# A change to a kernel

A Trainium2 kernel in Tile. Each change is traced through the code before it is run; then its result is given, and at the end why.

## The inputs

From the reference program:

~~~python
kernel_name = 'mk_conv_preact_d2_conv_nhwc128_61e03d'
~~~

The reference program's inputs, by name, type and shape:

~~~text
x: float32 [32, 56, 56, 128]
L0_conv_rpb_table: float32 [169, 4]
L0_conv_w_qkv: float32 [384, 128]
L0_conv_w_proj: float32 [128, 128]
L0_conv_b_proj: float32 [128]
L1_conv_w0: float32 [128, 128, 32]
L1_conv_w1: float32 [128, 128, 32]
L1_conv_W1: float32 [128, 512]
L1_conv_b1: float32 [512]
L1_conv_W2: float32 [512, 128]
L1_conv_b2: float32 [128]
~~~

## The kernel

This version passes the check below.

~~~python
from contextlib import ExitStack
import numpy as np
import concourse.bass as bass
import concourse.tile as tile
from concourse import mybir
from concourse.masks import make_identity
from concourse._compat import with_exitstack
F32 = mybir.dt.float32
AF = mybir.ActivationFunctionType
ALU = mybir.AluOpType
AX = mybir.AxisListType
P = 128
S = 56
C = 128
WS = 7
SS = 3
SE = S + SS
NH = 4
HD = C // NH
WT = WS * WS
NWR = S // WS
RT = WS * S
NT = S * S
NM = 32
FF = 512
NF = FF // P
TC = 2 * S
NCH = NT // TC
NG = NT // (8 * S)
GT = 8 * S
NL = 4 * S
JP = 64
HB = 512
HALVES = (slice(0, P // 2), slice(P // 2, P))
SQRT_S = float(np.sqrt(float(S)))
QS = HD ** (-0.5)
FF_GROUPS = (3 * P,) * 7 + (7 * JP,)
PW = JP + WT
CONV_BEGIN = NWR // 2 + 1
@with_exitstack
def swin_fourier_kernel(
    ctx: ExitStack,
    tc: tile.TileContext,
    x: bass.AP,
    rpb_rev: bass.AP,
    w_qkv_t: bass.AP,
    w_proj_t: bass.AP,
    b_proj: bass.AP,
    w0: bass.AP,
    w1: bass.AP,
    W1: bass.AP,
    b1: bass.AP,
    W2: bass.AP,
    b2: bass.AP,
    shift_mask: bass.AP,
    group_avg: bass.AP,
    dct: bass.AP,
    idct_w: bass.AP,
    idct_h: bass.AP,
    out: bass.AP,
):
    nc = tc.nc
    NB = x.shape[0]
    const = ctx.enter_context(tc.tile_pool(name="const", bufs=1))
    big = ctx.enter_context(tc.tile_pool(name="big", bufs=1))
    work = ctx.enter_context(tc.tile_pool(name="work", bufs=2))
    small = ctx.enter_context(tc.tile_pool(name="small", bufs=4))
    psum = ctx.enter_context(tc.tile_pool(name="psum", bufs=2, space=bass.MemoryType.PSUM))
    dram = ctx.enter_context(tc.tile_pool(name="dram", bufs=2, space=bass.MemoryType.DRAM))
    def bank(tag, bufs):
        return psum.tile([P, HB], F32, tag=tag, name=tag, bufs=bufs)
    def attn_bank():
        return bank("pa", 4)
    def conv_bank():
        return bank("pc", 4)
    def chunks_of(t, b, n0, n1):
        tok = t[b].rearrange("h w c -> (h w) c")
        wrap = (S - SS) // 2
        if n0 < wrap:
            e = min(n1, wrap)
            part = tok[SS * S + n0 * TC : SS * S + e * TC].rearrange("(n p) c -> p n c", p=TC)
            yield n0, e, slice(0, TC), part
        if n0 <= wrap < n1:
            yield wrap, wrap + 1, slice(0, S), t[b, S - 1].unsqueeze(1)
            yield wrap, wrap + 1, slice(S, TC), t[b, 0].unsqueeze(1)
        if n1 > wrap + 1:
            a = max(n0, wrap + 1)
            t0 = (2 * a + SS) % S * S
            part = tok[t0 : t0 + (n1 - a) * TC].rearrange("(n p) c -> p n c", p=TC)
            yield a, n1, slice(0, TC), part
    def load_image(b):
        t = big.tile([TC, NCH, C], F32, tag="xl", name="xl", bufs=2)
        h = NCH // 2
        for n0, n1 in ((0, h), (h, NCH)):
            for a, e, p, src in chunks_of(x, b, n0, n1):
                nc.sync.dma_start(t[p, a:e], src)
        return t
    xls = {0: load_image(0)}
    FIRST = ("gavg", "wqkv", "bproj")
    def const_load(shape, src, name):
        t = const.tile(shape, F32, tag=name, name=name)
        (nc.scalar if name in FIRST else nc.sync).dma_start(t, src)
        return t
    ident = const.tile([P, P], F32, tag="ident", name="ident")
    make_identity(nc, ident)
    ident_x = const.tile([TC, 2, SE], F32, tag="ident_x", name="ident_x")
    for r in range(2):
        nc.vector.tensor_copy(ident_x[:, r, :S], ident[:TC, r * S : (r + 1) * S])
        nc.vector.tensor_copy(ident_x[:, r, S:], ident[:TC, r * S : r * S + SS])
    gavg = const_load([P, P], group_avg, "gavg")
    wqkv = const_load([P, 3 * C], w_qkv_t, "wqkv")
    wproj = const_load([P, C], w_proj_t, "wproj")
    bproj = const_load([TC, C], b_proj.partition_broadcast(TC), "bproj")
    rpb = work.tile([P, 4, C], F32, tag="zT", name="rpb", bufs=4).rearrange("p n c -> p (n c)")
    rpb = rpb[:, : NH * WT].rearrange("p (h y x) -> p h y x", h=NH, y=WS)
    nc.vector.memset(rpb, 0.0)
    span = 2 * WS - 1
    with nc.allow_non_contiguous_dma(reason="relative position bias, once"):
        cols = work.tile([P, 4, C], F32, tag="zT", name="rpb_cols", bufs=4).rearrange("p n c -> p (n c)")
        cols = cols[:WS, : NH * span * WS].rearrange("p (h y x) -> p h y x", h=NH, y=span)
        for ix in range(WS):
            src = bass.AP(
                rpb_rev.tensor, rpb_rev.offset + WS - 1 - ix, [[span, NH * span], [1, WS]]
            )
            (nc.scalar if ix % 2 else nc.sync).dma_start(
                cols[ix : ix + 1].rearrange("p h y x -> p (h y) x"), src.unsqueeze(0)
            )
        for iy in range(WS):
            nc.sync.dma_start(
                rpb[iy * WS : (iy + 1) * WS], cols[:, :, WS - 1 - iy : span - iy]
            )
    nc.sync.dma_start(rpb[JP : JP + WT], rpb[0:WT])
    mask_sb = const.tile([P, 2, 2, WT], F32, tag="mask", name="mask")
    nc.vector.memset(mask_sb, 0.0)
    for hh in range(2):
        rows = slice(hh * JP, hh * JP + WT)
        for k, src in enumerate((shift_mask[:, 0, 0:WT], shift_mask[:, 2, JP : JP + WT])):
            nc.sync.dma_start(mask_sb[rows, :, k], src.rearrange("r p j -> p r j"))
    NP = NWR // 2
    bm = const.tile([P, 2, 2, NP, 2, WT], F32, tag="bm", name="bm")
    nc.gpsimd.memset(bm, 0.0)
    rpb_f = rpb.rearrange("p (t u) y x -> p t u (y x)", u=2)
    for r in range(2):
        for t in range(2):
            for half in range(2):
                rows = slice(half * JP, half * JP + WT)
                for k, p0, p1 in ((0, 0, NP - half), (1, NP - half, NP)):
                    for p in range(p0, p1):
                        nc.vector.tensor_tensor(
                            bm[rows, r, t, p],
                            rpb_f[rows, t],
                            mask_sb[rows, r, k].unsqueeze(1).to_broadcast([WT, 2, WT]),
                            ALU.add,
                        )
    dct_w = const_load([TC, 2 * NM], dct, "dct_w")
    dct_h = const.tile([TC, 2 * NM], F32, tag="dct_h", name="dct_h")
    for r in range(0, TC, S):
        nc.sync.dma_start(dct_h[r : r + S - SS], dct[r + SS : r + S])
        nc.sync.dma_start(dct_h[r + S - SS : r + S], dct[r : r + SS])
    idctw = const.tile([P, 2 * S], F32, tag="idctw", name="idctw")
    idcth = const.tile([P, S, 2], F32, tag="idcth", name="idcth")
    with nc.allow_non_contiguous_dma(reason="constant, once"):
        for blk in range(8):
            li = blk // 4
            ls = slice(blk * NM // 2, (blk + 1) * NM // 2)
            modes = slice(blk // 2 * NM + blk % 2, (blk // 2 + 1) * NM, 2)
            nc.sync.dma_start(idctw[ls], idct_w[modes, li * 2 * S : (li + 1) * 2 * S])
            src = idct_h.rearrange("p (h r) -> p h r", r=4)[modes, :, 2 * li : 2 * li + 2]
            nc.sync.dma_start(idcth[ls, : S - SS], src[:, SS:])
            nc.sync.dma_start(idcth[ls, S - SS :], src[:, :SS])
    idcth = idcth.rearrange("p h r -> p (h r)")
    w1sb = const_load([P, NM, C], w1, "w1sb")
    w0sb = const_load([P, NM, C], w0, "w0sb")
    wff1 = const_load([P, FF], W1, "wff1")
    b1sb = const_load([P, NF], b1.rearrange("(f p) -> p f", p=P), "b1sb")
    wff2 = const_load([P, NF, C], W2.rearrange("(f p) o -> p f o", p=P), "wff2")
    b2sb = const_load([P, C], b2.partition_broadcast(P), "b2sb")
    mhalf = const.tile([P, 1], F32, tag="mhalf", name="mhalf")
    nc.gpsimd.memset(mhalf, -0.5)
    gmean = const.tile([TC, P], F32, tag="gmean", name="gmean")
    nc.gpsimd.memset(gmean, 1.0 / (4 * NT))
    k_sb = [big.tile([P, 2, NWR, WT], F32, tag=f"k{i}", name=f"k{i}") for i in range(2)]
    heads = const.tile([P, 2], F32, tag="heads", name="heads")
    nc.vector.memset(heads, 0.0)
    for h in range(NH):
        nc.vector.memset(heads[h * HD : (h + 1) * HD, h % 2 : h % 2 + 1], 1.0)
    q_sb, v_sb, a_sb = [], [], []
    for i in range(2):
        q_sb.append(big.tile([P, RT + JP - WT], F32, tag=f"q{i}", name=f"q{i}"))
        nc.gpsimd.memset(q_sb[i], 0.0)
    for i in range(3):
        v_sb.append(big.tile([P, NWR // 2, C], F32, tag=f"v{i}", name=f"v{i}"))
    for i in range(2):
        a_sb.append(big.tile([P, NH, NP, JP], F32, tag=f"a{i}", name=f"a{i}"))
        nc.gpsimd.memset(a_sb[i], 0.0)
    class Image:
        pass
    def image_begin(b):
        im = Image()
        im.b = b
        im.x = xls.pop(b) if b in xls else load_image(b)
        im.xw, im.aT = {}, {}
        im.st = small.tile([P, NWR, 6], F32, tag="st0", name="st0", bufs=2)
        im.part = small.tile([TC, 2, C // 4, NWR], F32, tag="part", name="part", bufs=1)
        im.scr = dram.tile([S, S, C], F32, tag="scr", name="scr", bufs=3)
        return im
    def image_group(im, i):
        pt = attn_bank()
        pt4 = pt[:, : 8 * S].rearrange("p (j r s) -> p j r s", r=8, s=WS)
        for c in range(4):
            nc.tensor.transpose(
                pt4[:, :, 2 * c : 2 * c + 2],
                im.x[:, WS * i // 2 + c],
                ident_x[:, :, SS:].rearrange("p r (j s) -> p j r s", s=WS),
            )
        mine = pt4[:, :, i % 2 : i % 2 + WS].rearrange("p j r s -> p j (r s)")
        im.xw[i] = big.tile([P, RT + JP - WT], F32, tag="xw", name="xw", bufs=10)
        nc.gpsimd.memset(im.xw[i][:, RT:], 0.0)
        xw = im.xw[i][:, :RT]
        nc.scalar.copy(xw.rearrange("p (j t) -> p j t", t=WT), mine)
        nc.vector.bn_stats(im.st[:, i], xw)
        n0, n1 = WS * i // 2, WS * (i + 1) // 2
        piece = im.x[:, n0:n1]
        nc.gpsimd.tensor_tensor(
            piece, piece, bproj.unsqueeze(1).to_broadcast([TC, n1 - n0, C]), ALU.add
        )
    def image_norm(im):
        mv = small.tile([P, 2], F32, tag="mv", name="mv")
        nc.vector.bn_aggr(mv, im.st)
        yield
        pg = attn_bank()
        nc.tensor.matmul(pg[:, 0:1], lhsT=gavg, rhs=mv[:, 0:1], start=True, stop=True)
        gm = small.tile([P, 1], F32, tag="gm", name="gm")
        nc.vector.tensor_copy(gm, pg[:, 0:1])
        nc.vector.tensor_scalar(im.xw[0][:, RT : RT + 1], gm, -1.0, None, ALU.mult)
        d = small.tile([P, 1], F32, tag="d", name="d")
        nc.vector.tensor_tensor(d, mv[:, 0:1], gm, ALU.subtract)
        e = small.tile([P, 1], F32, tag="e", name="e")
        nc.vector.scalar_tensor_tensor(
            out=e, in0=d, scalar=d, in1=mv[:, 1:2], op0=ALU.mult, op1=ALU.add
        )
        yield
        pv = attn_bank()
        nc.tensor.matmul(pv[:, 0:1], lhsT=gavg, rhs=e, start=True, stop=True)
        ve = small.tile([P, 1], F32, tag="ve", name="ve")
        nc.vector.tensor_scalar(ve, pv[:, 0:1], 1e-5, None, ALU.add)
        rstd = small.tile([P, 1], F32, tag="rstd0", name="rstd0")
        nc.gpsimd.tensor_tensor(rstd, ve, mhalf, ALU.pow)
        nb = small.tile([P, 1], F32, tag="nb0", name="nb0")
        nc.vector.scalar_tensor_tensor(
            out=nb, in0=gm, scalar=-1.0, in1=rstd, op0=ALU.mult, op1=ALU.mult
        )
        im.w = work.tile([P, 3 * C], F32, tag="wn", name="wn")
        yield
        nc.scalar.mul(im.w, wqkv, rstd)
        pb = attn_bank()
        nc.tensor.matmul(pb[:, 0:1], lhsT=wqkv[:, 2 * C :], rhs=nb, start=True, stop=True)
        im.bias = small.tile([P, 5], F32, tag="bqkv", name="bqkv")
        nc.vector.tensor_copy(im.bias[:, 2:3], pb[:, 0:1])
        yield
    def attn_qk(im, i, r, first):
        n = RT if i else RT + 1
        q, k, src = q_sb[r % 2], k_sb[r % 2], im.xw[i][:, :n]
        pq = attn_bank()
        nc.tensor.matmul(pq[:, :n], lhsT=im.w[:, 0:C], rhs=src, start=True, stop=True)
        if i == 0:
            nc.scalar.mul(im.bias[:, 0:1], pq[:, RT:n], QS)
        nc.scalar.activation(
            q[:, :RT], pq[:, :RT], AF.Identity, bias=im.bias[:, 0:1], scale=QS
        )
        pk = attn_bank()
        nc.tensor.matmul(pk[:, :n], lhsT=im.w[:, C : 2 * C], rhs=src, start=True, stop=True)
        if i == 0:
            for u in range(2):
                nc.scalar.mul(im.bias[:, 3 + u : 4 + u], pk[:, RT:n], heads[:, u : u + 1])
        pk3 = pk[:, :RT].rearrange("p (w j) -> p w j", j=WT)
        nc.scalar.activation(
            k[:, 0], pk3, AF.Identity, bias=im.bias[:, 3:4], scale=heads[:, 0:1]
        )
        if first:
            nc.scalar.activation(
                k[:, 1], pk3, AF.Identity, bias=im.bias[:, 4:5], scale=heads[:, 1:2]
            )
        else:
            nc.vector.tensor_scalar(
                k[:, 1], pk3, heads[:, 1:2], im.bias[:, 4:5], ALU.mult, ALU.add
            )
    def attn_v(im, i, r):
        pv = attn_bank()
        for w in (0, 2, 1, 3, 4, 6, 5, 7):
            hs = HALVES[w // 2 % 2]
            j = w // 4 * 2 + w % 2
            nc.tensor.matmul(
                pv[hs, j * C : (j + 1) * C],
                lhsT=im.xw[i][:, w * WT : w * WT + JP],
                rhs=im.w[:, 2 * C : 3 * C],
                start=True,
                stop=True,
            )
        nc.scalar.copy(v_sb[r % 3].rearrange("j p c -> j (p c)"), pv)
    def attn_scores(im, i, r):
        q, k, a = q_sb[r % 2], k_sb[r % 2], a_sb[r % 2]
        ps = [attn_bank(), attn_bank()]
        for pr in range(NP):
            for hp in range(2):
                cs = HALVES[hp]
                for e in range(2):
                    w = 2 * pr + e
                    nc.tensor.matmul(
                        ps[hp][HALVES[e], pr * 2 * WT : (pr + 1) * 2 * WT],
                        lhsT=q[cs, w * WT : w * WT + JP],
                        rhs=k[cs, :, w],
                        start=True,
                        stop=True,
                    )
        for hp in range(2):
            nc.vector.tensor_tensor(
                a[:, 2 * hp : 2 * hp + 2, :, 0:WT].rearrange("p u w j -> p w u j"),
                ps[hp][:, :RT].rearrange("p (w u j) -> p w u j", u=2, j=WT),
                bm[:, i // (NWR - 1), hp],
                ALU.add,
            )
    def attn_max(r):
        a3 = a_sb[r % 2].rearrange("p t w j -> p (t w) j")[:, :, 0:WT]
        mx = small.tile([P, 2 * NWR], F32, tag="mx", name="mx")
        nc.vector.tensor_reduce(mx, a3, axis=AX.X, op=ALU.max)
        nc.gpsimd.tensor_tensor(
            a3, a3, mx.unsqueeze(2).to_broadcast([P, 2 * NWR, WT]), ALU.subtract
        )
    def attn_exp(r):
        a3 = a_sb[r % 2].rearrange("p t w j -> p (t w) j")[:, :, 0:WT]
        nc.scalar.activation(a3, a3, AF.Exp)
    def attn_divide(r):
        a3 = a_sb[r % 2].rearrange("p t w j -> p (t w) j")[:, :, 0:WT]
        sm = small.tile([P, 2 * NWR], F32, tag="sm", name="sm")
        nc.vector.tensor_reduce(sm, a3, axis=AX.X, op=ALU.add)
        rs = small.tile([P, 2 * NWR], F32, tag="rs", name="rs")
        nc.vector.reciprocal(rs, sm)
        nc.gpsimd.tensor_tensor(
            a3, a3, rs.unsqueeze(2).to_broadcast([P, 2 * NWR, WT]), ALU.mult
        )
    def attn_transpose(im, i, r):
        a = a_sb[r % 2]
        im.aT[i] = []
        for hf in range(2):
            pt = attn_bank()
            for h in range(NH):
                nc.tensor.transpose(
                    pt[:PW, h * P : h * P + PW],
                    a[:PW, h, 2 * hf : 2 * hf + 2].rearrange("p w j -> p (w j)")[:, :PW],
                    ident[:PW, :PW],
                )
            aT = work.tile([P, 4, P], F32, tag="aT", name="aT", bufs=4)
            src = pt[:PW].rearrange("p (m x) -> p m x", x=P)[:, :, :PW]
            if hf:
                nc.scalar.copy(aT[:PW, :, :PW], src)
            else:
                nc.vector.tensor_copy(aT[:PW, :, :PW], src)
            im.aT[i].append(aT)
    def attn_values(im, i, r):
        v = v_sb[r % 3]
        po = [attn_bank(), attn_bank()]
        HALF = RT // 2
        po4 = [p[:, :HALF].rearrange("p (r n s) -> p n r s", r=WS, s=WS) for p in po]
        for f in range(2):
            for e in range(2):
                for h in range(NH):
                    for u in range(2):
                        ks = slice(u * JP, u * JP + WT)
                        nc.tensor.matmul(
                            po4[u][h * HD : (h + 1) * HD, 2 * f + e],
                            lhsT=v[ks, 2 * f + e, h * HD : (h + 1) * HD],
                            rhs=im.aT[i][f][ks, h, e * JP : e * JP + WT],
                            start=True,
                            stop=True,
                        )
        if i % 2 == 0:
            im.oT = work.tile([P, 2 * RT], F32, tag="oT", name="oT", bufs=1)
        oT = im.oT
        oTr = oT[:, i % 2 * RT : (i % 2 + 1) * RT].rearrange("p (r x) -> p r x", x=S)
        for u in range(2):
            src = po[u][:, :HALF].rearrange("p (r f x) -> p r f x", r=WS, f=2)
            x0 = SS + u * 2 * WS
            if not u:
                dst = bass.AP(
                    oTr.tensor, oTr[:, :, x0:].offset, [oTr.ap[0], [S, WS], [4 * WS, 2], [1, 2 * WS]]
                )
                parts = [(dst, src)]
            else:
                n = S - 4 * WS - x0
                parts = [
                    (oTr[:, :, x0 : x0 + 2 * WS], src[:, :, 0]),
                    (oTr[:, :, S - n : S], src[:, :, 1, :n]),
                    (oTr[:, :, 0:SS], src[:, :, 1, n:]),
                ]
            for d, f in parts:
                if u:
                    nc.vector.tensor_scalar(d, f, im.bias[:, 2:3], None, ALU.add)
                else:
                    nc.scalar.activation(d, f, AF.Identity, bias=im.bias[:, 2:3])
    def attn_project(im, i):
        oT = im.oT
        n0, n1 = WS * i // 2, WS * (i + 1) // 2
        base = i // 2 * WS
        pp = attn_bank()
        for n in range(n0, n1):
            nc.tensor.matmul(
                pp[:TC, (n - n0) * C : (n - n0 + 1) * C],
                lhsT=oT[:, (n - base) * TC : (n - base + 1) * TC],
                rhs=wproj,
                start=True,
                stop=True,
            )
        piece = im.x[:, n0:n1]
        nc.vector.tensor_tensor(
            piece,
            pp[:TC, : (n1 - n0) * C].rearrange("p (n c) -> p n c", c=C),
            piece,
            ALU.add,
        )
        nc.sync.dma_start(
            im.scr[2 * n0 : 2 * n1].rearrange("(n r) w c -> (r w) n c", r=2), piece
        )
    def attn_sums(im, i):
        n0, n1 = WS * i // 2, WS * (i + 1) // 2
        piece = im.x[:, n0:n1]
        nc.vector.tensor_reduce(
            im.part[:, 0, :, i],
            piece.rearrange("p n (g c) -> p g n c", c=4),
            axis=AX.XY,
            op=ALU.add,
        )
        yield
        sq = work.tile([TC, 4, C], F32, tag="z", name="sq", bufs=3)[:, : n1 - n0]
        nc.scalar.activation(sq, piece, AF.Square)
        nc.vector.tensor_reduce(
            im.part[:, 1, :, i],
            sq.rearrange("p n (g c) -> p g n c", c=4),
            axis=AX.XY,
            op=ALU.add,
        )
        yield
    def fourier_stats(im):
        tot = small.tile([TC, 2, C // 4], F32, tag="tot", name="tot")
        nc.vector.tensor_reduce(
            tot.rearrange("p k g -> p (k g)"),
            im.part.rearrange("p k g i -> p (k g) i"),
            axis=AX.X,
            op=ALU.add,
        )
        yield
        pg = attn_bank()
        nc.tensor.matmul(
            pg[:, : C // 2],
            lhsT=gmean,
            rhs=tot.rearrange("p k g -> p (k g)"),
            start=True,
            stop=True,
        )
        own = small.tile([P, 2, C // 4], F32, tag="own", name="own", bufs=1)
        nc.vector.scalar_tensor_tensor(
            out=own,
            in0=pg[:, : C // 2].rearrange("p (k g) -> p k g", k=2),
            scalar=4.0,
            in1=gavg.rearrange("p (g c) -> p g c", c=4)[:, :, 0]
            .unsqueeze(1)
            .to_broadcast([P, 2, C // 4]),
            op0=ALU.mult,
            op1=ALU.mult,
        )
        ms = small.tile([P, 2], F32, tag="ms", name="ms")
        nc.vector.tensor_reduce(ms, own, axis=AX.X, op=ALU.add)
        nm2 = small.tile([P, 1], F32, tag="nm2", name="nm2")
        nc.vector.scalar_tensor_tensor(
            out=nm2, in0=ms[:, 0:1], scalar=-1.0, in1=ms[:, 0:1], op0=ALU.mult, op1=ALU.mult
        )
        ve = small.tile([P, 1], F32, tag="ve1", name="ve1")
        nc.vector.scalar_tensor_tensor(
            out=ve, in0=nm2, scalar=1e-5, in1=ms[:, 1:2], op0=ALU.add, op1=ALU.add
        )
        rstd = small.tile([P, 1], F32, tag="rstd1", name="rstd1")
        nc.gpsimd.tensor_tensor(rstd, ve, mhalf, ALU.pow)
        shift = small.tile([P, 1], F32, tag="shift", name="shift")
        nc.vector.scalar_tensor_tensor(
            out=shift, in0=ms[:, 0:1], scalar=-SQRT_S, in1=rstd, op0=ALU.mult, op1=ALU.mult
        )
        im.rstd, im.shift = rstd, shift
        im.zT, im.zscr = {}, {}
        yield
    CH = 7
    def transform(im, width, g):
        if g == 0:
            y = big.tile([P, NM * S + JP - S], F32, tag="y", name="y", bufs=2)
            nc.gpsimd.memset(y[:, NM * S :], 0.0)
            if width:
                im.yw = y
            else:
                im.yh = y
        y = im.yw if width else im.yh
        if width:
            tok = im.x[:, CH * g : CH * (g + 1)]
        else:
            tok = im.cols.pop(g)
        dct_sb = dct_w if width else dct_h
        py = conv_bank()
        for c in range(CH):
            for hs in HALVES:
                nc.tensor.matmul(
                    py[hs, c * 2 * NM : (c + 1) * 2 * NM],
                    lhsT=tok[:, c, hs],
                    rhs=dct_sb,
                    start=True,
                    stop=True,
                )
        y = y[:, : NM * S].rearrange("p (k s) -> p k s", s=S)
        nc.scalar.mul(
            y[:, :, 2 * CH * g : 2 * CH * (g + 1)].rearrange("p k (n r) -> p k n r", r=2),
            py[:, : 2 * CH * NM].rearrange("p (n k r) -> p k n r", k=NM, r=2),
            im.rstd,
        )
        if g == NCH // CH - 1:
            nc.scalar.activation(y[:, 0], y[:, 0], AF.Identity, bias=im.shift)
    def load_columns(im, g):
        t = work.tile([TC, CH, C], F32, tag="htok", name="htok", bufs=2)
        src = im.scr.rearrange("h (n r) c -> r h n c", r=2)
        for r in range(2):
            nc.sync.dma_start(t[r * S : (r + 1) * S], src[r, :, CH * g : CH * (g + 1)])
        im.cols[g] = t
    def mix(im, width, g):
        y, wmix = (im.yw, w0sb) if width else (im.yh, w1sb)
        if g == 0:
            im.zscr[width] = dram.tile([S, 2, NM // 2, C], F32, tag="zscr", name="zscr", bufs=3)
        pz = conv_bank()
        for c in range(4):
            for u in range(2):
                k = 8 * g + 2 * c + u
                nc.tensor.matmul(
                    pz[u * JP : (u + 1) * JP, c * C : (c + 1) * C],
                    lhsT=y[:, k * S : k * S + JP],
                    rhs=wmix[:, k],
                    start=True,
                    stop=True,
                )
        z = work.tile([P, 4, C], F32, tag="z", name="z", bufs=3)
        nc.scalar.copy(z.rearrange("p k c -> p (k c)"), pz)
        for u in range(2):
            nc.sync.dma_start(
                im.zscr[width][:, u, 4 * g : 4 * g + 4], z[u * JP : u * JP + S]
            )
    LINES = [(l, min(16, S - l)) for l in range(0, S, 16)]
    def load_modes(im, width, g):
        l0, n = LINES[g]
        zT = work.tile([P, 4, C], F32, tag="zT", name="zT", bufs=4)
        nc.sync.dma_start(
            zT[:, : n // 4],
            im.zscr[width][l0 : l0 + n].rearrange("(m r) u k c -> (r u k) m c", r=4),
        )
        im.zT[width, g] = zT
    def modes_back(im, width, g):
        if width and g == 0:
            im.xf = big.tile([P, S, S], F32, tag="xf", name="xf", bufs=2)
        zT = im.zT.pop((width, g))
        idct = idctw if width else idcth
        l0, n = LINES[g]
        nch = n // 4
        px = [conv_bank(), conv_bank()]
        for c in range(nch):
            for li, ls in enumerate(HALVES):
                for hs in HALVES:
                    nc.tensor.matmul(
                        px[li][hs, c * 2 * S : (c + 1) * 2 * S],
                        lhsT=zT[ls, c, hs],
                        rhs=idct[ls, :],
                        start=True,
                        stop=True,
                    )
        for li in range(2):
            src = px[li][:, : nch * 2 * S]
            if width:
                dst = im.xf[:, l0 : l0 + n].rearrange("p (c l r) w -> p l c (r w)", l=2, r=2)
                (nc.vector.tensor_copy if li else nc.scalar.copy)(
                    dst[:, li], src.rearrange("p (c m) -> p c m", c=nch)
                )
            else:
                dst = im.xf[:, :, l0 : l0 + n].rearrange("p h (c l r) -> p l c h r", l=2, r=2)
                nc.vector.tensor_tensor(
                    dst[:, li],
                    src.rearrange("p (c h r) -> p c h r", c=nch, r=2),
                    dst[:, li],
                    ALU.add,
                )
    def ff_in(im, g):
        t0, n = sum(FF_GROUPS[:g]), FF_GROUPS[g]
        k, last = n // P, n % P
        xff = im.xf.rearrange("p r w -> p (r w)")
        scr_tok = im.scr.rearrange("h w c -> (h w) c")
        res = work.tile([P, 4, C], F32, tag="res", name="res")
        nc.sync.dma_start(
            res[:, :k], scr_tok[t0 : t0 + k * P].rearrange("(n p) c -> p n c", p=P)
        )
        if last:
            nc.sync.dma_start(res[:last, k], scr_tok[t0 + k * P : t0 + n])
        for c0, c1, m in ((0, k, P), (k, k + 1, last)):
            if m:
                nc.gpsimd.tensor_tensor(
                    res[:m, c0:c1],
                    res[:m, c0:c1],
                    b2sb[:m].unsqueeze(1).to_broadcast([m, c1 - c0, C]),
                    ALU.add,
                )
        im.res = res
        im.hid = []
        for f in range(NF):
            ph = conv_bank()
            nc.tensor.matmul(
                ph[:, :n],
                lhsT=wff1[:, f * P : (f + 1) * P],
                rhs=xff[:, t0 : t0 + n],
                start=True,
                stop=True,
            )
            hf = work.tile([P, max(FF_GROUPS)], F32, tag="hid", name="hid", bufs=NF)
            nc.scalar.activation(hf[:, :n], ph[:, :n], AF.Relu, bias=b1sb[:, f : f + 1])
            im.hid.append(hf)
    def ff_out(im, g):
        t0, n = sum(FF_GROUPS[:g]), FF_GROUPS[g]
        k, last = n // P, n % P
        res = im.res
        out_tok = out[im.b].rearrange("h w c -> (h w) c")
        chunks = [P] * k + ([last] if last else [])
        pf = conv_bank()
        for c, m in enumerate(chunks):
            for f in range(NF):
                nc.tensor.matmul(
                    pf[:m, c * C : (c + 1) * C],
                    lhsT=im.hid[f][:, c * P : c * P + m],
                    rhs=wff2[:, f],
                    start=(f == 0),
                    stop=(f == NF - 1),
                )
        for c0, c1, m in ((0, k, P), (k, k + 1, last)):
            if m:
                nc.vector.tensor_tensor(
                    res[:m, c0:c1],
                    pf[:m, c0 * C : c1 * C].rearrange("p (n c) -> p n c", c=C),
                    res[:m, c0:c1],
                    ALU.add,
                )
        c = 0
        while c < len(chunks):
            m = chunks[c]
            o = t0 + c * P + SS * S
            if o < NT < o + m:
                nc.sync.dma_start(out_tok[o:NT], res[: NT - o, c])
                nc.sync.dma_start(out_tok[: o + m - NT], res[NT - o : m, c])
                c += 1
                continue
            e = c + 1
            while e < len(chunks) and chunks[e] == m and (o >= NT or o + (e + 1 - c) * m <= NT):
                e += 1
            o %= NT
            nc.sync.dma_start(
                out_tok[o : o + (e - c) * m].rearrange("(n p) c -> p n c", p=m), res[:m, c:e]
            )
            c = e
    images = {}
    STEPS = NWR // 2
    FF_BEGIN = 4
    def row(r):
        return (images[r // NWR], r % NWR) if 0 <= r < NB * NWR else (None, 0)
    def rows(g):
        return [(*row(r), r) for r in (2 * g, 2 * g + 1) if row(r)[0]]
    def fourier(g):
        b, d = divmod(g - CONV_BEGIN, STEPS)
        return [(images[b - k], d + k * STEPS) for k in (1, 0) if 0 <= b - k < NB]
    first_done = set()
    def once(what, r):
        return (what, r) not in first_done
    def step(g):
        prev, cur, b, i = rows(g - 1), rows(g), *divmod(g, STEPS)
        conv = fourier(g)
        following = images.get(b + 1)
        def groups(js):
            if following:
                for j in js:
                    image_group(following, j)
        norm = None
        if following and i == STEPS - 1:
            norm = image_norm(following)
        if i == STEPS - 1:
            groups((6, 7))
        if norm:
            next(norm)
        for im, d in conv:
            if d >= FF_BEGIN:
                ff_in(im, 2 * (d - FF_BEGIN))
        for im, j, r in prev:
            if once("divide", r):
                attn_divide(r)
        sums = []
        for im, j, r in rows(g - 2):
            if once("sums", r):
                sums.append(attn_sums(im, j))
                next(sums[-1])
        for im, j, r in cur:
            attn_qk(im, j, r, False)
        if norm:
            next(norm)
        for k in sums:
            next(k)
        for im, d in conv:
            if d == 0:
                im.stats = fourier_stats(im)
                im.cols = {}
                next(im.stats)
                load_columns(im, 0)
                load_columns(im, 1)
            if d in (2, 3):
                for k in range(len(LINES)):
                    load_modes(im, d == 2, k)
        for im, d in conv:
            if d >= FF_BEGIN:
                ff_out(im, 2 * (d - FF_BEGIN))
                ff_in(im, 2 * (d - FF_BEGIN) + 1)
        for im, d in conv:
            if d == 0:
                next(im.stats)
        if norm:
            next(norm)
        if i == STEPS - 2:
            groups((0, 1, 2))
        for im, j, r in prev:
            attn_transpose(im, j, r)
        for im, j, r in prev[:1]:
            attn_values(im, j, r)
        for k in range(2):
            for im, d in conv:
                if d in (2, 3):
                    modes_back(im, d == 2, k)
        for im, j, r in cur:
            attn_scores(im, j, r)
        for k in range(2, 4):
            for im, d in conv:
                if d in (2, 3):
                    modes_back(im, d == 2, k)
        for im, j, r in cur:
            attn_max(r)
        for im, d in conv:
            if d == 0:
                for k in range(4):
                    transform(im, True, k)
            if d in (0, 1):
                for k in (2 * d, 2 * d + 1):
                    transform(im, False, k)
                    if d == 0:
                        load_columns(im, k + 2)
            if d in (1, 2):
                for k in range(4):
                    mix(im, d == 1, k)
        for im, j, r in cur:
            attn_v(im, j, r)
        for im, j, r in prev[1:]:
            attn_values(im, j, r)
        for im, j, r in cur:
            attn_exp(r)
        for im, d in conv:
            if d >= FF_BEGIN:
                ff_out(im, 2 * (d - FF_BEGIN) + 1)
        for im, j, r in prev:
            attn_project(im, j)
        if i == 1 and b + 1 < NB:
            images[b + 1] = image_begin(b + 1)
        if i == STEPS - 2:
            groups((3, 4, 5))
        if norm:
            next(norm)
    def next_image(cycle):
        b, i = divmod(cycle, NWR)
        if b + 1 < NB:
            if i == 2:
                images[b + 1] = image_begin(b + 1)
            for j in {4: (0, 1), 5: (2, 3, 4), 6: (5, 6, 7)}.get(i, ()):
                image_group(images[b + 1], j)
    def first_rows(cycle, norm):
        im, i = row(cycle)
        attn_qk(im, i, cycle, True)
        if cycle:
            attn_exp(cycle - 1)
        next(norm)
        last, j = row(cycle - 3)
        if last:
            attn_project(last, j)
        im2, i2 = row(cycle - 2)
        if im2:
            attn_transpose(im2, i2, cycle - 2)
        if cycle:
            attn_divide(cycle - 1)
            first_done.add(("divide", cycle - 1))
        attn_scores(im, i, cycle)
        attn_max(cycle)
        if im2:
            attn_values(im2, i2, cycle - 2)
        if last:
            for _ in attn_sums(last, j):
                pass
            first_done.add(("sums", cycle - 3))
        attn_v(im, i, cycle)
        next(norm)
        next_image(cycle)
        if cycle == NWR - 1:
            attn_exp(cycle)
            attn_project(im2, i2)
        next(norm)
    def nothing():
        while True:
            yield
    ET = mybir.EngineType
    with tc.manual_schedule(engines={ET.PE, ET.Activation, ET.DVE, ET.Pool}):
        images[0] = image_begin(0)
        for i in range(NWR):
            image_group(images[0], i)
        for _ in image_norm(images[0]):
            pass
        norm = nothing()
        for cycle in range(NWR):
            first_rows(cycle, norm)
            norm = nothing()
            if cycle == NWR - 2 and NB > 1:
                norm = image_norm(images[1])
                next(norm)
        for g in range(STEPS, NB * STEPS + CONV_BEGIN + FF_BEGIN + len(FF_GROUPS) // 2 - STEPS):
            step(g)
def _constants():
    inner, edge = np.zeros(WS, np.int64), (np.arange(WS) >= WS - SS).astype(np.int64)
    mask = np.zeros((2, 3, P, WT), np.float32)
    for r, rows in enumerate((inner, edge)):
        for s in range(3):
            for half in range(2):
                cols = edge if (s == 2 and half == 1) else inner
                region = (2 * rows[:, None] + cols[None, :]).reshape(-1)
                m = np.where(region[:, None] != region[None, :], -100.0, 0.0)
                mask[r, s, half * JP : half * JP + WT] = m
    gavg = np.kron(np.eye(C // 4), np.full((4, 4), 0.25)).astype(np.float32)
    n = np.arange(S)
    d = np.cos(np.pi * (n[None, :] + 0.5) * np.arange(NM)[:, None] / S) * np.sqrt(2.0 / S)
    d[0] = np.sqrt(1.0 / S)
    two, four = np.eye(2), np.eye(4)
    dct = np.einsum("rq,kw->rwkq", two, d).reshape(TC, 2 * NM)
    idct_w = np.einsum("rq,kw->rkqw", four, d).reshape(4 * NM, NL)
    idct_h = np.einsum("rq,kh->rkhq", four, d).reshape(4 * NM, NL)
    out = {"shift_mask": mask, "group_avg": gavg, "dct": dct}
    out |= {"idct_w": idct_w, "idct_h": idct_h}
    return {k: np.ascontiguousarray(v, dtype=np.float32) for k, v in out.items()}
def kernel(**inputs):
    import concourse.bacc as _bacc
    from concourse.bass_utils import run_bass_kernel_spmd as _run
    x = np.asarray(inputs["x"])
    given = {
        "x": x,
        "rpb_rev": np.asarray(inputs["L0_conv_rpb_table"])[::-1].T,
        "w_qkv_t": np.asarray(inputs["L0_conv_w_qkv"]).T,
        "w_proj_t": np.asarray(inputs["L0_conv_w_proj"]).T,
        "b_proj": inputs["L0_conv_b_proj"],
        "w0": np.asarray(inputs["L1_conv_w0"]).transpose(0, 2, 1),
        "w1": np.asarray(inputs["L1_conv_w1"]).transpose(0, 2, 1),
        "W1": inputs["L1_conv_W1"],
        "b1": inputs["L1_conv_b1"],
        "W2": inputs["L1_conv_W2"],
        "b2": inputs["L1_conv_b2"],
    }
    given |= _constants()
    nc = _bacc.Bacc("TRN2", target_bir_lowering=False, num_devices=1)
    arrays, args = {}, []
    for name, a in given.items():
        a = np.ascontiguousarray(a)
        arrays[f"in_{name}_dram"] = a
        args.append(
            nc.dram_tensor(
                f"in_{name}_dram", a.shape, mybir.dt.from_np(a.dtype), kind="ExternalInput"
            ).ap()
        )
    args.append(nc.dram_tensor("out_0_dram", x.shape, F32, kind="ExternalOutput").ap())
    with tile.TileContext(nc) as tc:
        swin_fourier_kernel(tc, *args)
    r = _run(nc, [arrays], core_ids=[0])
    return r.results[0]["out_0_dram"]
~~~

## The check

Each version is built for the chip and then run in the instruction-level simulator with its race detector on. The run must end, and the outputs must be finite and agree with the reference within bounds. A version can fail by a data race, a semaphore race, a deadlock, NaN or inf, wrong values, a read of memory that it has not written, or a refusal by the build. The simulator fills memory that was never written with NaN and refuses most reads of bytes that still belong to an earlier tile. Tile gives a tile its slot at its first write; tiles of one tag take their slots in the order in which the code first writes them, while other ready work may be reordered; a deadlock over slots is found when the kernel is built.

## Change 1, to the kernel above

~~~diff
--- before.py
+++ after.py
@@ -665,7 +665,7 @@
             c = e
     images = {}
     STEPS = NWR // 2
-    FF_BEGIN = 4
+    FF_BEGIN = 6
     def row(r):
         return (images[r // NWR], r % NWR) if 0 <= r < NB * NWR else (None, 0)
     def rows(g):
@@ -706,24 +706,23 @@
             attn_qk(im, j, r, False)
         if norm:
             next(norm)
+        for im, d in conv:
+            if d == 0:
+                im.cols = {}
+                load_columns(im, 0)
+                load_columns(im, 1)
+            if 2 <= d < FF_BEGIN:
+                for k in range(2):
+                    load_modes(im, d < 4, d % 2 * 2 + k)
+        for im, d in conv:
+            if d >= FF_BEGIN:
+                ff_out(im, 2 * (d - FF_BEGIN))
+                ff_in(im, 2 * (d - FF_BEGIN) + 1)
         for k in sums:
             next(k)
         for im, d in conv:
             if d == 0:
                 im.stats = fourier_stats(im)
-                im.cols = {}
-                next(im.stats)
-                load_columns(im, 0)
-                load_columns(im, 1)
-            if d in (2, 3):
-                for k in range(len(LINES)):
-                    load_modes(im, d == 2, k)
-        for im, d in conv:
-            if d >= FF_BEGIN:
-                ff_out(im, 2 * (d - FF_BEGIN))
-                ff_in(im, 2 * (d - FF_BEGIN) + 1)
-        for im, d in conv:
-            if d == 0:
                 next(im.stats)
         if norm:
             next(norm)
@@ -731,18 +730,19 @@
             groups((0, 1, 2))
         for im, j, r in prev:
             attn_transpose(im, j, r)
+        for im, d in conv:
+            if d == 0:
+                next(im.stats)
+        def back(k):
+            for im, d in conv:
+                if 2 <= d < FF_BEGIN:
+                    modes_back(im, d < 4, d % 2 * 2 + k)
+        back(0)
+        for im, j, r in cur:
+            attn_scores(im, j, r)
+        back(1)
         for im, j, r in prev[:1]:
             attn_values(im, j, r)
-        for k in range(2):
-            for im, d in conv:
-                if d in (2, 3):
-                    modes_back(im, d == 2, k)
-        for im, j, r in cur:
-            attn_scores(im, j, r)
-        for k in range(2, 4):
-            for im, d in conv:
-                if d in (2, 3):
-                    modes_back(im, d == 2, k)
         for im, j, r in cur:
             attn_max(r)
         for im, d in conv:
~~~

### Trace

1. The hunks, in order.
 - Hunk 1: `FF_BEGIN` goes from 4 to 6. It feeds the `ff_in`/`ff_out` indices and the last `range`.
 - Hunk 2a: `load_columns(im, 0)` and `(im, 1)` (tag htok, 2 slots) and `load_modes` (tag zT, 4 slots) move ahead of `next(k)` for the sums. Modes are now loaded two per step for d = 2..5.
 - Hunk 2b: the middle `ff_out`/`ff_in` pair (tags res, hid, pc) moves ahead of the sums.
 - Hunk 2c: the first `next(im.stats)` stays after the sums.
 - Hunk 3a: the second `next(im.stats)` moves after `attn_transpose` (tag pa).
 - Hunk 3b: `back(0)`, scores, `back(1)`, then `attn_values` of `prev[:1]` (tags pc, pa, oT, xf).
 - `fourier`, `mix`, `transform` and the start-of-step and late `ff` calls are not in the diff.

2. Which d values occur? `b, d = divmod(g - CONV_BEGIN, STEPS)` with `CONV_BEGIN` = 8 // 2 + 1 = 5 and `STEPS` = 4, so d is 0..3. `fourier` then returns `(images[b - k], d + k * STEPS) for k in (1, 0)`, so an image is seen at 0..3 for k = 0 and at 4..7 for k = 1. No k = 2 exists, so 8 and 9 never occur.

3. Which feed-forward groups run? `FF_GROUPS` has 8 entries: seven of 384 and one of 448, sum 3136 = NT. The calls are `ff_in(im, 2 * (d - FF_BEGIN))`, its `ff_out`, and the pair at index +1. Before the change, d = 4..7 gave groups 0,1 / 2,3 / 4,5 / 6,7, all eight. After it, d = 6 gives 0,1 and d = 7 gives 2,3. Groups 4..7 would need d = 8 and 9, which step 2 rules out.

4. Does the longer outer range recover them? The end is NB*4 + 5 + 6 + 4 - 4 = 4*NB + 11, so the last g is 4*NB + 10. For image NB-1, g = 4*NB + 8 gives divmod(4*NB + 3, 4) = (NB, 3), so d = 7. g = 4*NB + 9 gives (NB+1, 0), where k = 1 asks for image NB and fails `0 <= b - k < NB`. The final two steps have an empty `conv`. For earlier images the same happens: after d = 7 the image leaves `conv`. The suspicion stands for every image and any NB.

5. Which bytes are missed? `o = t0 + c * P + SS * S` with SS*S = 168. Groups 0..3 cover t0 = 0..1535, so output tokens 168..1703 are written. Tokens 1704..3135 and, through the wrap at NT, 0..167 have no writer: 1600 of 3136 per image. The only stores to `out` are those in `ff_out`. That DRAM stays as it was before the run.

6. Does something fail earlier, at the build? Slots of zT: two loads per step at d = 2..5. Image b at d = 4,5 overlaps image b+1 at d = 0,1, which loads no modes, and d = 6,7 loads none either. So only two tiles are filled per step, each popped by `back` in the same step. Four slots suffice.

7. Mode indices: `d % 2 * 2 + k` gives 0,1 at d = 2 and 2,3 at d = 3 for width (`d < 4`), then 0,1 and 2,3 for height at d = 4 and 5. `im.xf` is made on width and g == 0, at d = 2, `back(0)`. The height part adds onto xf after all four width groups have written it. First use in `ff_in` is at d = 6. This closes.

8. zscr: the height scratch is written by `mix` at d = 2 and read through d = 5. The sequence is w_b (d = 1), h_b (d = 2), w_{b+1} (b's d = 5), h_{b+1} (b's d = 6). The fourth comes after the last read of w_b at d = 3. The fifth comes at b's d = 9, after the last read of h_b at d = 5. No cycle.

9. xf, 2 slots: image b+2 allocates at b's d = 10, after b's d = 7. scr: image b+3 is first projected at g = 4b + 13, while b's last `ff_in` is at d = 7, g = 4b + 12. This also closes; the missing groups happen to shorten the lifetime.

10. Stats: `fourier_stats` needs `im.part` complete. At d = 0, g = 4b + 5, `rows(g - 2)` are the image's last two rows, and `for k in sums: next(k)` precedes creation and first `next`. The second `next` comes after the transposes and sets `im.rstd` before `transform`. Two yields, two calls. `load_columns` reads scr, whose last pieces were projected in step g - 1.

11. Attention order: scores write `a_sb[r % 2]` after `attn_transpose` of prev has read both buffers. `attn_values` of `prev[:1]` still precedes `attn_v` of cur, so v slot (2g-2) % 3 = (2g+1) % 3 is read before it is overwritten. Scores' banks are drained by the DVE adds before the values take banks, in code order; pa has 4. `modes_back` takes 2 of the 4 pc banks and drains them in the same call.

12. hid and res: each `ff_in` is followed by its `ff_out` before the next `ff_in` for the same image, and only one image has d >= 6 at a time. Four hid and two res slots hold.

13. Weighing. The build and the run should end: slots and orderings close. The certain fault is that feed-forward groups 4..7 never run, so 1600 tokens per image of `out` have no store. The simulator fills never-written memory with NaN and no instruction reads `out`, so the forecast is non-finite values found in the output. If the output buffer instead started at zeros, the same fault would show as wrong values; that is the less likely form under the stated fill.

Verdict before the run: it produces NaN or inf (chance of passing: 3 in 100).

### Result

The version produced NaN or inf.

~~~text
output 0 (32, 56, 56, 128): relative error nan (under 2e-2 is asked for); farthest at (0, 0, 0, 0): nan for -1.4507943391799927; 6553600 of 12845056 elements are not finite
~~~

## Trying a fix

Steps 2 and 3 found this fault; the message's 6553600 non-finite elements are step 5's 1600 tokens times 128 channels times 32 images, and (0, 0, 0, 0) is wrapped token 0. `fourier` needs k = 2, stopped at d = 9; it is assumed, not shown, that step 9's `scr` lifetime then needs a fourth slot.

~~~diff
--- before.py
+++ after.py
@@ -203,5 +203,5 @@
         im.st = small.tile([P, NWR, 6], F32, tag="st0", name="st0", bufs=2)
         im.part = small.tile([TC, 2, C // 4, NWR], F32, tag="part", name="part", bufs=1)
-        im.scr = dram.tile([S, S, C], F32, tag="scr", name="scr", bufs=3)
+        im.scr = dram.tile([S, S, C], F32, tag="scr", name="scr", bufs=4)
         return im
     def image_group(im, i):
@@ -673,5 +673,7 @@
     def fourier(g):
         b, d = divmod(g - CONV_BEGIN, STEPS)
-        return [(images[b - k], d + k * STEPS) for k in (1, 0) if 0 <= b - k < NB]
+        end = FF_BEGIN + len(FF_GROUPS) // 2
+        ages = [(b - k, d + k * STEPS) for k in (2, 1, 0)]
+        return [(images[n], age) for n, age in ages if 0 <= n < NB and age < end]
     first_done = set()
     def once(what, r):
~~~

With k = 2, d = 8 and 9 run groups 4 to 7; the bound drops d = 10 and 11, which would index past `FF_GROUPS`. The last g, 4 * NB + 10, is exactly d = 9 of the last image. `scr` of image b is read at g = 4b + 14. `xf` is reused at 4b + 15. The remaining risk is wrong finite values that NaN hid. Chance of passing: 90 in 100.

The patched version passed the check.

The run confirms that the added stages fill the whole output within bounds; the patched version was not run on a chip. It cures the fault. The try's "then needs a fourth slot" is not proven.

## Why change 1 failed

The deciding rule comes from the code: a stage runs only if `fourier` returns its d, and the outer `range` adds steps, not stages. The NaN fill comes from the check's description. Before the change `k in (1, 0)` was enough, because `FF_BEGIN = 4` put all eight groups at d = 4 to 7. By the code, a chip would also leave those tokens of `out` unwritten, holding whatever was there (not run).

The trace in hindsight. The forecast was right, and steps 2 to 5 decided it. The result also settles the doubt in step 13 about an output starting at zeros: it was NaN. Step 9 counts the `scr` lifetime only for the failing version, as it half says. Once the missing groups run, the last `ff_in` of image b moves from g = 4b + 12 to 4b + 14, past the first projection of image b + 3 at 4b + 13.

To carry over. When a software-pipelined stage is moved later by a constant such as `FF_BEGIN`, enumerate the stage numbers that the dispatcher (`fourier`) can return, since a longer outer range does not extend them. Then count the stored tokens against the output size.
